# A change to a kernel

A Trainium2 kernel in raw Bass. Each change is traced through the code before it is run; then its result is given, and at the end why.

## The inputs

From the reference program:

~~~python
kernel_name = 'mk_adj_resnorm_d1_adj_r2_15dd5a'
_drawn_inputs = setup_inputs
def setup_inputs(seed: int=0):
    np.random.seed(seed)
    _w = jnp.asarray
    def _rec_inputs():
        import jax
        import jax.numpy as jnp
        _gk = jax.random.key(seed)
        x = -1.394e-06 + 0.9999 * jax.random.normal(jax.random.fold_in(_gk, 1), (4096, 256), jnp.float32)
        _a = jax.random.bernoulli(jax.random.fold_in(_gk, 2), 0.00390625, (4096, 4096))
        _a = jnp.logical_or(_a, jnp.swapaxes(_a, -1, -2))
        _a = jnp.logical_or(_a, jnp.eye(4096, dtype=bool))
        adj = _a
        return (x, adj)
    x, adj = _rec_inputs()
    def _L0_gnn_setup():
        import jax, jax.numpy as jnp
        import numpy as np
        import math
        N = 4096
        D_IN = 256
        LOCAL_D = 256
        GLOBAL_D = 256
        key = jax.random.key(seed)
        ks = jax.random.split(key, 16)
        s = 1.0 / math.sqrt(D_IN)
        adj = jax.random.bernoulli(ks[0], 0.01, (N, N))
        adj = adj | jnp.eye(N, dtype=bool)
        return {'adj_matrix': adj, 'x': jax.random.normal(ks[1], (N, D_IN), jnp.float32), 'masked_x': jax.random.normal(ks[2], (N, D_IN), jnp.float32), 'Wlq': jax.random.normal(ks[3], (D_IN, LOCAL_D), jnp.float32) * s, 'Wlk': jax.random.normal(ks[4], (D_IN, LOCAL_D), jnp.float32) * s, 'Wlv': jax.random.normal(ks[5], (D_IN, D_IN), jnp.float32) * s, 'blv': jax.random.normal(ks[6], (D_IN,), jnp.float32) * 0.01, 'Wgq': jax.random.normal(ks[7], (D_IN, GLOBAL_D), jnp.float32) * s, 'Wgk': jax.random.normal(ks[8], (D_IN, GLOBAL_D), jnp.float32) * s, 'Wgv': jax.random.normal(ks[9], (D_IN, D_IN), jnp.float32) * s, 'bgv': jax.random.normal(ks[10], (D_IN,), jnp.float32) * 0.01, 'Wes': jax.random.normal(ks[11], (D_IN, 1), jnp.float32) * s, 'Wev': jax.random.normal(ks[12], (D_IN, D_IN), jnp.float32) * s, 'bev': jax.random.normal(ks[13], (D_IN,), jnp.float32) * 0.01}
    _L0_gnn_all = _L0_gnn_setup()
    _L0_gnn_in = {k: v for k, v in _L0_gnn_all.items() if k in ('masked_x', 'Wlq', 'Wlk', 'Wlv', 'blv', 'Wgq', 'Wgk', 'Wgv', 'bgv', 'Wes', 'Wev', 'bev')}
    del _L0_gnn_all
    return {'x': x, 'adj': adj, 'L0_gnn_masked_x': _L0_gnn_in['masked_x'], 'L0_gnn_Wlq': _L0_gnn_in['Wlq'], 'L0_gnn_Wlk': _L0_gnn_in['Wlk'], 'L0_gnn_Wlv': _L0_gnn_in['Wlv'], 'L0_gnn_blv': _L0_gnn_in['blv'], 'L0_gnn_Wgq': _L0_gnn_in['Wgq'], 'L0_gnn_Wgk': _L0_gnn_in['Wgk'], 'L0_gnn_Wgv': _L0_gnn_in['Wgv'], 'L0_gnn_bgv': _L0_gnn_in['bgv'], 'L0_gnn_Wes': _L0_gnn_in['Wes'], 'L0_gnn_Wev': _L0_gnn_in['Wev'], 'L0_gnn_bev': _L0_gnn_in['bev']}
def setup_inputs(seed=0):
    import zlib
    import numpy as np
    out = dict(_drawn_inputs(seed))
    spreads = {}
    factors = {'L0_gnn_blv': 8.0,
     'L0_gnn_Wgq': 64.0,
     'L0_gnn_Wgk': 64.0,
     'L0_gnn_Wgv': 64.0,
     'L0_gnn_bgv': 64.0,
     'L0_gnn_Wes': 2.816,
     'L0_gnn_bev': 41.158}
    for name, (base, spread) in spreads.items():
        noise = np.random.default_rng([zlib.crc32(name.encode()), seed]).standard_normal(out[name].shape)
        drawn = base * np.exp(spread * noise) if base else spread * noise
        out[name] = jnp.asarray(drawn.astype(out[name].dtype))
    for name, factor in factors.items():
        out[name] = (out[name] * factor).astype(out[name].dtype)
    return out
~~~

## The kernel

This version passes the check below. Parts that the changes do not touch are left out, as marked.

~~~python
from contextlib import ExitStack
import concourse.bass as bass
from concourse import mybir
from concourse.alu_op_type import AluOpType as ALU
F32 = mybir.dt.float32
F32R = mybir.dt.float32r
U8 = mybir.dt.uint8
ACT = mybir.ActivationFunctionType
AX_X = mybir.AxisListType.X
P = 128
N = 4096
D = 256
C = D // P
TILES = N // P
PAIRS = TILES // 2
KEYS = 512
BLOCKS = N // KEYS
SUB = KEYS // P
PIECES = 4
PIECE = N // PIECES
SCALE = D ** -0.5
# ... lines 22 to 28 stand in the diff
    return not isinstance(i, int) or 0 <= i < PAIRS
def at_least(engine, semaphore, value):
    if not isinstance(value, int) or value > 0:
        engine.wait_ge(semaphore, value)
def keep_apart(engine):
    engine.nop(nofuse=True)
def gnn_resnorm(nc, x, adj, masked_x, wlq, wlk, wlv, blv, wgq, wgk, wgv, bgv, wes, wev, bev, out):
    with ExitStack() as ctx:
        def sb(name, shape, dt, where=ctx):
# ... lines 38 to 75 stand in the diff
        xmean = sb("xmean", [P, C, P], F32, prep)
# ... lines 77 to 97 stand in the diff
        wv_loaded = sem("wv_loaded")
        wg_loaded = sem("wg_loaded")
        x_loaded = [sem(f"x_loaded{k}") for k in range(2)]
        prep_pe = sem("prep_pe")
        prep_dve = sem("prep_dve")
        xt_ready = sem("xt_ready")
# ... lines 104 to 112 stand in the diff
        out_stored = [sem(f"out_stored{k}") for k in range(2)]
        bias_ready = sem("bias_ready")
        s_ready = sem("s_ready")
# ... lines 116 to 120 left out
        pt_hi_ready = sem("pt_hi_ready")
        pt_ready = sem("pt_ready")
        pv_done = sem("pv_done")
# ... lines 124 to 132 stand in the diff
        rden_ready = sem("rden_ready")
        gv_added = sem("gv_added")
        o_used = sem("o_used")
        ev_used = sem("ev_used")
# ... lines 137 to 144 left out
        x_blocks = x.rearrange("(b a p) d -> b p a d", a=SUB, p=P)
# ... lines 146 to 152 left out
        def one_row(b):
            return b.rearrange("(a n) -> a n", a=1)
        @block.sync
        def _(sp):
            def load_x(b, par, i):
                sp.dma_start(x_in[par][:], x_blocks[b]).then_inc(x_loaded[par], 16)
            sp.dma_start(raw["wlq"][:], rows_by_chunk(wlq)).then_inc(wl_loaded, 16)
            sp.dma_start(raw["wlk"][:], rows_by_chunk(wlk)).then_inc(wl_loaded, 16)
# ... lines 161 to 170 stand in the diff
            sp.dma_start(raw["we"][:, :, 0:D], rows_by_chunk(wev)).then_inc(wg_loaded, 16)
            with nc.allow_non_contiguous_dma(reason="one column"):
                sp.dma_start(raw["we"][:, :, D + 1:D + 2], rows_by_chunk(wes)).then_inc(wg_loaded, 16)
            sp.dma_start(bgv_all[:], one_row(bgv).to_broadcast([P, D])).then_inc(wg_loaded, 16)
            with sp.Fori(0, BLOCKS // 2 - 1) as i:
                for par in range(2):
# ... lines 177 to 184 stand in the diff
                if exists(i + 1):
                    at_least(sp, bias_ready, PIECES * (t + 1))
                    sp.dma_start(adj_in[par][:], adj_tiles[t + 2]).then_inc(adj_loaded[par], 16)
                    if par == 0:
# ... lines 189 to 194 stand in the diff
                if exists(i - 1):
                    sp.wait_ge(y_ready, t - 1)
                    sp.dma_start(out_tiles[t - 2], y[par][:]).then_inc(out_stored[par], 16)
# ... lines 198 to 200 left out
            with sp.Fori(1, PAIRS - 1) as i:
# ... lines 202 to 205 left out
                tile(i, 1)
            for par in range(2):
# ... lines 208 to 225 stand in the diff
                    gp.wait_ge(adj_loaded[par], 16 * (i + 1))
                cols = slice(piece * PIECE, (piece + 1) * PIECE)
# ... lines 228 to 235 stand in the diff
            def inverse_deviation(i, par):
                t = 2 * i + par
                gp.wait_ge(mean_ready, t + 1)
                keep_apart(gp)
                gp.tensor_scalar(var_eps[:], mean_var[:, 1:2], EPS, 1.0, ALU.add,
                                 ALU.mult).then_inc(var_ready, 1)
                gp.wait_ge(var_ready, t + 1)
                gp.tensor_tensor(rstd[:], var_eps[:], minus_half[:], ALU.pow).then_inc(rstd_ready, 1)
            def tile(i, par):
                ni, npar = back(i, par, -1)
                fi, fpar = back(i, par, 2)
                if exists(ni):
                    bias(ni, npar, 0)
                    bias(ni, npar, 1)
                if exists(fi):
                    inverse_deviation(fi, fpar)
                if exists(ni):
# ... lines 253 to 258 left out
            with gp.Fori(1, PAIRS - 1) as i:
# ... lines 260 to 265 left out
        def _(pe):
            def three_passes(o, w_hi, w_lo, m_hi, m_lo, start, stop):
                pe.matmul(o, w_hi, m_hi, start=start, stop=False, skip_group_check=True)
                pe.matmul(o, w_hi, m_lo, start=False, stop=False, skip_group_check=True)
                return pe.matmul(o, w_lo, m_hi, start=False, stop=stop, skip_group_check=True)
            def transpose_weight(w, bank):
                for cc in range(C):
                    for r in range(C):
                        last = pe.transpose(ps[:, bank, cc * D + r * P:cc * D + (r + 1) * P],
                                            w[:, r, cc * P:(cc + 1) * P], ident[:])
# ... lines 276 to 312 stand in the diff
                for cc in range(C):
                    for a in range(SUB):
                        last = pe.transpose(ps[:, 2 * par + cc, a * P:(a + 1) * P],
                                            x_in[par][:, a, cc * P:(cc + 1) * P], ident[:])
# ... lines 317 to 372 stand in the diff
                if g % 2 == 0:
                    pe.wait_ge(exp_ready, PIECES * (2 * i + par) + g * PIECES // BLOCKS + 1)
                at_least(pe, pt_ready, u - 1)
                for k in range(SUB):
                    last = pe.transpose(ps[:, T_BANK + g % 2, k * P:(k + 1) * P],
                                        score[par][:, g * KEYS + k * P:g * KEYS + (k + 1) * P],
                                        ident[:])
                last.then_inc(t_ready, 1)
            def weigh_values(i, par, g):
                u = 2 * BLOCKS * i + BLOCKS * par + g
                pe.wait_ge(pt_ready, u + 1)
                if g == 0:
                    at_least(pe, o_used, 2 * i + par - 1)
                for k in range(SUB):
                    chunk = g * SUB + k
                    w = slice(k * P, (k + 1) * P)
                    pe.matmul(ps[:, O_BANK + par, :], pt_hi[g % 2][:, w], val[:, chunk, :],
                              start=(chunk == 0), stop=False, skip_group_check=True)
                    last = pe.matmul(ps[:, O_BANK + par, 0:D], pt_lo[g % 2][:, w], val[:, chunk, 0:D],
# ... lines 392 to 406 stand in the diff
                ti, tpar = back(i, par, 1 if j >= 1 else 2)
                if exists(ti):
                    transpose_weights(ti, tpar, (j - 1) % BLOCKS)
# ... lines 410 to 422 stand in the diff
                        slot(i, par, j)
            pair(0)
# ... lines 425 to 427 left out
            pair(PAIRS)
        @block.scalar
# ... lines 430 to 457 stand in the diff
                    act.wait_ge(max_ready, t + 1)
                    at_least(act, ev_used, t - 1)
                    act.activation(parts[par][:, PIECES:PIECES + 2], ev[par][:, D:D + 2], ACT.Exp,
                                   bias=neg_max[par][:]).then_inc(ge_ready, 1)
                cols = slice(piece * PIECE, (piece + 1) * PIECE)
                act.activation(score[par][:, cols], score[par][:, cols], ACT.Exp,
                               bias=neg_max[par][:],
                               accum_out=parts[par][:, piece:piece + 1]).then_inc(exp_ready, 1)
            def weights_hi(i, par, g):
                u = 2 * BLOCKS * i + BLOCKS * par + g
                act.wait_ge(t_ready, u + 1)
# ... lines 469 to 480 stand in the diff
                    exps(pi, ppar, j)
# ... lines 482 to 494 stand in the diff
            pair(PAIRS - 1)
# ... lines 496 to 520 stand in the diff
                ins.then_inc(prep_dve, 1)
                dve.wait_ge(prep_dve, steps[0])
            def at(mark):
# ... lines 524 to 600 stand in the diff
                if j % 2 == 0:
                    dve.wait_ge(bias_ready, PIECES * (2 * i + par) + j * PIECES // BLOCKS + 1)
                keep_apart(dve)
                mine = score[par][:, j * KEYS:(j + 1) * KEYS]
                dve.tensor_tensor_reduce(mine, ps[:, S_BANK + j % 2, :], mine, 1.0, LOWEST, ALU.add,
                                         ALU.max, ev[par][:, D + 2 + j:D + 3 + j]).then_inc(s_masked, 1)
            def row_max(i, par):
                t = 2 * i + par
                dve.wait_ge(s_masked, BLOCKS * (t + 1))
# ... lines 610 to 615 stand in the diff
                dve.tensor_tensor(pt_lo[g % 2][:], ps[:, T_BANK + g % 2, :],
                                  pt_hi[g % 2][:].bitcast(F32), ALU.subtract).then_inc(pt_ready, 1)
            def finish(i, par, j):
                t = 2 * i + par
                o = ps[:, O_BANK + par, :]
                m_row, x_row = fin_in[par][:, 0, :], fin_in[par][:, 1, :]
                if j == 2:
                    dve.wait_ge(exp_ready, PIECES * (t + 1))
                    dve.tensor_reduce(den[:], parts[par][:], AX_X, ALU.add).then_inc(den_ready, 1)
                    dve.wait_ge(den_ready, t + 1)
                    dve.reciprocal(rden[:], den[:]).then_inc(rden_ready, 1)
                    dve.wait_ge(pv_done, BLOCKS * (t + 1))
                    dve.scalar_tensor_tensor(acc[:], gv[:], parts[par][:, PIECES:PIECES + 1],
                                             o[:, 0:D], ALU.mult, ALU.add).then_inc(gv_added, 1)
                    dve.wait_ge(gv_added, t + 1)
                    dve.tensor_tensor(acc[:], o[:, D:2 * D], acc[:], ALU.add).then_inc(o_used, 1)
                if j == 3:
                    dve.wait_ge(o_used, t + 1)
                    dve.scalar_tensor_tensor(acc[:], ev[par][:, 0:D], parts[par][:, PIECES + 1:PIECES + 2],
                                             acc[:], ALU.mult, ALU.add).then_inc(ev_used, 1)
                    dve.wait_ge(ev_used, t + 1)
                    dve.wait_ge(rden_ready, t + 1)
                    dve.wait_ge(fin_loaded[par], 32 * (i + 1))
                    dve.scalar_tensor_tensor(acc[:], acc[:], rden[:], m_row, ALU.mult,
                                             ALU.max).then_inc(res_ready, 1)
                    dve.wait_ge(res_ready, t + 1)
                    dve.tensor_tensor(acc[:], acc[:], x_row, ALU.add).then_inc(fin_used, 1)
                if j == 4:
                    dve.wait_ge(fin_used, t + 1)
                    dve.bn_stats(stats[:], acc[:]).then_inc(stats_ready, 1)
# ... lines 646 to 648 left out
                if j == 6:
                    dve.wait_ge(rstd_ready, t + 1)
                    at_least(dve, out_stored[par], 16 * i)
# ... lines 652 to 664 stand in the diff
                        row_max(i, par)
# ... lines 666 to 671 stand in the diff
            def pair(i):
                for par in range(2):
                    for j in range(BLOCKS):
                        slot(i, par, j)
            pair(0)
            with dve.Fori(1, PAIRS - 1) as i:
                pair(i)
# ... lines 679 to 690 stand in the diff
    import numpy as _np
    import concourse.bacc as _bacc
# ... lines 693 to 696 left out
    for name in _INS:
        a = _np.ascontiguousarray(inputs[name])
        arrays[f"in_{name}_dram"] = a
        args.append(nc.dram_tensor(f"in_{name}_dram", a.shape, _mybir.dt.from_np(a.dtype), kind="ExternalInput").ap())
    o = nc.dram_tensor("out_0_dram", (N, D), F32, kind="ExternalOutput").ap()
# ... lines 702 to 704 left out
~~~

## The check

Each version is built for the chip and then run in the instruction-level simulator with its race detector on. The run must end, and the outputs must be finite and agree with the reference within bounds. A version can fail by a data race, a semaphore race, a deadlock, NaN or inf, wrong values, a read of memory that it has not written, or a refusal by the build. The simulator fills memory that was never written with NaN and refuses most reads of bytes that still belong to an earlier tile.

## Change 1, to the kernel above

~~~diff
--- before.py
+++ after.py
@@ -22,7 +22,7 @@
 MASKED = 1.0e9
 LOWEST = -3.0e38
 EPS = 1.0e-5
-S_BANK, T_BANK, O_BANK, Q_BANK, E_BANK = 0, 2, 4, 6, 7
+S_BANK, T_BANK, O_BANK, M_BANK, E_BANK = 0, 2, 4, 6, 7
 def back(i, par, n):
     return i - (n + 1 - par) // 2, (par - n) % 2
 def exists(i):
@@ -38,38 +38,34 @@
             return where.enter_context(nc.sbuf_tensor(name, shape, dt))
         def sem(name):
             return ctx.enter_context(nc.semaphore(name))
-        xt_hi = sb("xt_hi", [P, C, N], F32R)
-        xt_lo = sb("xt_lo", [P, C, N], F32R)
+        kt_hi = sb("kt_hi", [P, C, N], F32R)
+        kt_lo = sb("kt_lo", [P, C, N], F32R)
         val = sb("val", [P, N // P, 2 * D], F32R)
         ident = sb("ident", [P, P], F32)
-        a_hi = sb("a_hi", [P, C, D], F32R)
-        a_lo = sb("a_lo", [P, C, D], F32R)
         we_hi = sb("we_hi", [P, C, D + 2], F32R)
         we_lo = sb("we_lo", [P, C, D + 2], F32R)
-        bias_pick = sb("bias_pick", [P, P], F32R)
-        bias_e = sb("bias_e", [P, D + 2], F32R)
+        bev_all = sb("bev_all", [P, D + 2], F32)
         gv = sb("gv", [P, D], F32)
         minus_half = sb("minus_half", [P, 1], F32)
         adj_in = [sb("adj_in0", [P, N], U8)]
         m_in = sb("m_in", [P, 2, D], F32)
-        mt_hi = sb("mt_hi", [P, C, 2 * P], F32R)
-        mt_lo = sb("mt_lo", [P, C, 2 * P], F32R)
-        qt_hi = [sb(f"qt_hi{k}", [P, C, P], F32R) for k in range(2)]
-        qt_lo = [sb(f"qt_lo{k}", [P, C, P], F32R) for k in range(2)]
+        mt_hi = [sb(f"mt_hi{k}", [P, C, P], F32R) for k in range(2)]
+        mt_lo = [sb(f"mt_lo{k}", [P, C, P], F32R) for k in range(2)]
         prep = ExitStack()
-        raw = {k: sb(f"raw_{k}", [P, C, D], F32, prep) for k in ("wlq", "wlk", "wgq", "wgk", "wgv")}
-        wq_t = sb("wq_t", [P, C, D], F32, prep)
-        wk_t = sb("wk_t", [P, C, D], F32, prep)
         x_in = [sb(f"x_in{k}", [P, SUB, D], F32, prep) for k in range(2)]
         xs_hi = [sb(f"xs_hi{k}", [P, C, KEYS], F32R, prep) for k in range(2)]
         xs_lo = [sb(f"xs_lo{k}", [P, C, KEYS], F32R, prep) for k in range(2)]
-        raw["wlv"] = sb("raw_wlv", [P, C, D], F32, prep)
-        raw["we"] = sb("raw_we", [P, C, D + 2], F32, prep)
+        raw = {k: sb(f"raw_{k}", [P, C, D], F32, prep) for k in ("wlq", "wlk", "wlv")}
+        wk_t = sb("wk_t", [P, C, D], F32, prep)
+        a_hi = sb("a_hi", [P, C, D], F32R, prep)
+        a_lo = sb("a_lo", [P, C, D], F32R, prep)
         wv_hi = sb("wv_hi", [P, C, D], F32R, prep)
         wv_lo = sb("wv_lo", [P, C, D], F32R, prep)
-        raw_bias = sb("raw_bias", [P, 2, D], F32, prep)
-        low_bias = sb("low_bias", [P, 2, D], F32R, prep)
-        bias_v = sb("bias_v", [P, D], F32R, prep)
+        blv_all = sb("blv_all", [P, D], F32, prep)
+        v_sum = sb("v_sum", [P, SUB, D], F32, prep)
+        wq_t = sb("wq_t", [P, C, D], F32, prep)
+        raw.update({k: sb(f"raw_{k}", [P, C, D], F32, prep) for k in ("wgq", "wgk", "wgv")})
+        raw["we"] = sb("raw_we", [P, C, D + 2], F32, prep)
         bgv_all = sb("bgv_all", [P, D], F32, prep)
         xsum = sb("xsum", [P, C, BLOCKS], F32, prep)
         xtot = sb("xtot", [P, C], F32, prep)
@@ -77,21 +73,22 @@
         gk = sb("gk", [P, C], F32, prep)
         prep.close()
         score = [sb(f"score{k}", [P, N], F32) for k in range(2)]
-        adj_in.append(sb("adj_in1", [P, N], U8))
-        pt_hi = [sb(f"pt_hi{k}", [P, KEYS], F32R) for k in range(2)]
-        pt_lo = [sb(f"pt_lo{k}", [P, KEYS], F32R) for k in range(2)]
-        fin_in = [sb(f"fin_in{k}", [P, 2, D], F32) for k in range(2)]
         ev = [sb(f"ev{k}", [P, D + 2 + BLOCKS], F32) for k in range(2)]
         neg_max = [sb(f"neg_max{k}", [P, 1], F32) for k in range(2)]
         parts = [sb(f"parts{k}", [P, PIECES + 2], F32) for k in range(2)]
+        adj_in.append(sb("adj_in1", [P, N], U8))
         den = sb("den", [P, 1], F32)
         rden = sb("rden", [P, 1], F32)
-        acc = sb("acc", [P, D], F32)
         stats = sb("stats", [P, 6], F32)
         mean_var = sb("mean_var", [P, 2], F32)
         var_eps = sb("var_eps", [P, 1], F32)
         rstd = sb("rstd", [P, 1], F32)
+        acc = sb("acc", [P, D], F32)
         y = [sb(f"y{k}", [P, D], F32) for k in range(2)]
+        spare = sb("spare", [P, 3 * D], F32)
+        pt_hi = [sb(f"pt_hi{k}", [P, KEYS], F32R) for k in range(2)]
+        pt_lo = [sb(f"pt_lo{k}", [P, KEYS], F32R) for k in range(2)]
+        fin_in = [sb(f"fin_in{k}", [P, 2, D], F32) for k in range(2)]
         ps = ctx.enter_context(nc.psum_tensor("ps", [P, 8, KEYS], F32))
         consts_ready = sem("consts_ready")
         wl_loaded = sem("wl_loaded")
@@ -104,9 +101,12 @@
         xs_hi_ready = sem("xs_hi_ready")
         xs_ready = sem("xs_ready")
         v_ready = sem("v_ready")
+        v_summed = sem("v_summed")
         v_hi_ready = sem("v_hi_ready")
         v_split = sem("v_split")
-        x_stored = sem("x_stored")
+        k_ready = sem("k_ready")
+        k_hi_ready = sem("k_hi_ready")
+        k_split = sem("k_split")
         adj_loaded = [sem(f"adj_loaded{k}") for k in range(2)]
         m_loaded = sem("m_loaded")
         fin_loaded = [sem(f"fin_loaded{k}") for k in range(2)]
@@ -124,9 +124,6 @@
         mt_ready = sem("mt_ready")
         mt_hi_ready = sem("mt_hi_ready")
         mt_split = sem("mt_split")
-        q_ready = sem("q_ready")
-        qt_hi_ready = sem("qt_hi_ready")
-        qt_split = sem("qt_split")
         e_ready = sem("e_ready")
         e_copied = sem("e_copied")
         den_ready = sem("den_ready")
@@ -161,10 +158,8 @@
             sp.dma_start(m_in[:], m_pairs[0]).then_inc(m_loaded, 16)
             load_x(0, 0, 0)
             sp.dma_start(raw["wlv"][:], rows_by_chunk(wlv)).then_inc(wv_loaded, 16)
-            sp.wait_ge(consts_ready, 1)
-            for row in (0, 32):
-                sp.dma_start(raw_bias[row:row + 1, 0, :], one_row(blv)).then_inc(wv_loaded, 16)
-                sp.dma_start(raw_bias[row:row + 1, 1, :], one_row(bev)).then_inc(wv_loaded, 16)
+            sp.dma_start(blv_all[:], one_row(blv).to_broadcast([P, D])).then_inc(wv_loaded, 16)
+            sp.dma_start(bev_all[:, 0:D], one_row(bev).to_broadcast([P, D])).then_inc(wv_loaded, 16)
             load_x(1, 1, 0)
             for name, w in (("wgq", wgq), ("wgk", wgk), ("wgv", wgv)):
                 sp.dma_start(raw[name][:], rows_by_chunk(w)).then_inc(wg_loaded, 16)
@@ -177,8 +172,7 @@
                     sp.wait_ge(xt_ready, 2 * i + par + 1)
                     load_x(2 * i + par + 2, par, i)
             sp.dma_start(adj_in[0][:], adj_tiles[0]).then_inc(adj_loaded[0], 16)
-            sp.wait_ge(prep_pe, PREP_PE)
-            sp.wait_ge(prep_dve, PREP_DVE)
+            sp.wait_ge(v_split, BLOCKS)
             sp.dma_start(adj_in[1][:], adj_tiles[1]).then_inc(adj_loaded[1], 16)
             def tile(i, par):
                 t = 2 * i + par
@@ -189,6 +183,8 @@
                         sp.wait_ge(mt_ready, i + 1)
                         sp.dma_start(m_in[:], m_pairs[i + 1]).then_inc(m_loaded, 16)
                 if exists(i):
+                    if isinstance(i, int) and t == 0:
+                        sp.wait_ge(prep_dve, PREP_DVE)
                     at_least(sp, fin_used, t - 1)
                     sp.dma_start(fin_in[par][:, 0, :], m_tiles[t]).then_inc(fin_loaded[par], 16)
                     sp.dma_start(fin_in[par][:, 1, :], x_tiles[t]).then_inc(fin_loaded[par], 16)
@@ -208,18 +204,12 @@
                 sp.wait_ge(out_stored[par], 16 * PAIRS)
         @block.gpsimd
         def _(gp):
-            gp.memset(raw_bias[:], 0.0).then_inc(consts_ready, 1)
             gp.memset(ident[:], 0.0).then_inc(consts_ready, 1)
-            gp.wait_ge(consts_ready, 2)
+            gp.wait_ge(consts_ready, 1)
             gp.affine_select(out=ident[:], in_=ident[:], compare_op=ALU.not_equal, fill=1.0, base=0,
                              pattern=[[-1, P]], channel_multiplier=1).then_inc(consts_ready, 1)
-            gp.memset(bias_pick[:].bitcast(F32), 0.0).then_inc(consts_ready, 1)
-            gp.memset(bias_v[:].bitcast(F32), 0.0).then_inc(consts_ready, 1)
-            gp.memset(bias_e[:].bitcast(F32), 0.0).then_inc(consts_ready, 1)
             gp.memset(minus_half[:], -0.5).then_inc(consts_ready, 1)
-            gp.wait_ge(consts_ready, 7)
-            for row in (0, 32):
-                gp.memset(bias_pick[row:row + 1, :].bitcast(F32), 1.0).then_inc(consts_ready, 1)
+            gp.memset(bev_all[:, D:D + 2], 0.0).then_inc(consts_ready, 1)
             def bias(i, par, piece):
                 t = 2 * i + par
                 if piece == 0:
@@ -228,8 +218,7 @@
                 if not isinstance(i, int) or i > 0:
                     gp.wait_ge(t_ready, BLOCKS * (t - 2) + (piece + 1) * BLOCKS // PIECES)
                 elif piece == 0 and par == 0:
-                    gp.wait_ge(prep_dve, PREP_DVE)
-                    gp.wait_ge(prep_pe, PREP_PE)
+                    gp.wait_ge(v_split, BLOCKS)
                 keep_apart(gp)
                 gp.tensor_scalar(score[par][:, cols], adj_in[par][:, cols], -1.0, MASKED,
                                  ALU.add, ALU.mult).then_inc(bias_ready, 1)
@@ -276,37 +265,17 @@
                 return last
             def transpose_masked_x(i):
                 pe.wait_ge(m_loaded, 16 * (i + 1))
-                if not isinstance(i, int) or i > 0:
-                    pe.wait_ge(e_copied, 2 * i)
+                at_least(pe, mt_split, 2 * i)
                 for cc in range(C):
                     for a in range(2):
-                        last = pe.transpose(ps[:, E_BANK, cc * D + a * P:cc * D + (a + 1) * P],
+                        last = pe.transpose(ps[:, M_BANK, cc * D + a * P:cc * D + (a + 1) * P],
                                             m_in[:, a, cc * P:(cc + 1) * P], ident[:])
                 last.then_inc(mt_ready, 1)
-            def queries(i):
-                pe.wait_ge(mt_split, i + 1)
-                if not isinstance(i, int) or i > 0:
-                    pe.wait_ge(qt_split, 2 * i)
-                for oc in range(C):
-                    for cc in range(C):
-                        cols = slice(oc * P, (oc + 1) * P)
-                        last = three_passes(ps[:, Q_BANK, oc * D:(oc + 1) * D], a_hi[:, cc, cols],
-                                            a_lo[:, cc, cols], mt_hi[:, cc, :], mt_lo[:, cc, :],
-                                            cc == 0, cc == C - 1)
-                last.then_inc(q_ready, 1)
-            pe.wait_ge(consts_ready, 9)
+            pe.wait_ge(consts_ready, 2)
             pe.wait_ge(wl_loaded, 32)
-            transpose_weight(raw["wlq"], 0)
-            transpose_weight(raw["wlk"], 1).then_inc(prep_pe, 1)
+            transpose_weight(raw["wlq"], 4)
+            transpose_weight(raw["wlk"], 5).then_inc(prep_pe, 1)
             transpose_masked_x(0)
-            pe.wait_ge(prep_dve, DVE_WT)
-            for r in range(C):
-                for cc in range(C):
-                    last = pe.matmul(ps[:, 2, r * D:(r + 1) * D], wq_t[:, cc, r * P:(r + 1) * P],
-                                     wk_t[:, cc, :], start=(cc == 0), stop=(cc == C - 1))
-            last.then_inc(prep_pe, 1)
-            pe.wait_ge(prep_dve, DVE_A)
-            queries(0)
             def x_transpose(b, par, i):
                 pe.wait_ge(x_loaded[par], 16 * (i + 1))
                 at_least(pe, xs_ready, b - 1)
@@ -317,56 +286,78 @@
                 last.then_inc(xt_ready, 1)
             def values(b, par):
                 pe.wait_ge(xs_ready, b + 1)
-                pe.wait_ge(v_split, b)
+                at_least(pe, v_summed, b)
                 for a in range(SUB):
-                    o = ps[:, O_BANK + 2 * par + a // 2, (a % 2) * D:(a % 2 + 1) * D]
+                    o = ps[:, O_BANK + a // 2, (a % 2) * D:(a % 2 + 1) * D]
                     rows = slice(a * P, (a + 1) * P)
                     for cc in range(C):
-                        three_passes(o, xs_hi[par][:, cc, rows], xs_lo[par][:, cc, rows],
-                                     wv_hi[:, cc, :], wv_lo[:, cc, :], cc == 0, False)
-                    last = pe.matmul(o, bias_pick[:], bias_v[:], start=False, stop=True,
-                                     skip_group_check=True)
+                        last = three_passes(o, xs_hi[par][:, cc, rows], xs_lo[par][:, cc, rows],
+                                            wv_hi[:, cc, :], wv_lo[:, cc, :], cc == 0, cc == C - 1)
                 last.then_inc(v_ready, 1)
+            def keys(b, par):
+                at_least(pe, k_split, b)
+                for oc in range(C):
+                    for cc in range(C):
+                        cols = slice(oc * P, (oc + 1) * P)
+                        last = three_passes(ps[:, M_BANK + oc, :], a_hi[:, cc, cols], a_lo[:, cc, cols],
+                                            xs_hi[par][:, cc, :], xs_lo[par][:, cc, :], cc == 0,
+                                            cc == C - 1)
+                last.then_inc(k_ready, 1)
+            x_transpose(0, 0, 0)
+            pe.wait_ge(prep_dve, DVE_WT)
+            for r in range(C):
+                for cc in range(C):
+                    last = pe.matmul(ps[:, 7, r * D:(r + 1) * D], wk_t[:, cc, r * P:(r + 1) * P],
+                                     wq_t[:, cc, :], start=(cc == 0), stop=(cc == C - 1))
+            last.then_inc(prep_pe, 1)
             pe.wait_ge(prep_dve, DVE_WV)
-            pe.wait_ge(qt_split, 2)
-            x_transpose(0, 0, 0)
+            x_transpose(1, 1, 0)
+            values(0, 0)
+            pe.wait_ge(prep_dve, DVE_A)
+            pe.wait_ge(mt_split, 2)
+            keys(0, 0)
             with pe.Fori(0, BLOCKS // 2 - 1) as i:
-                x_transpose(2 * i + 1, 1, i)
-                values(2 * i, 0)
                 x_transpose(2 * i + 2, 0, i + 1)
                 values(2 * i + 1, 1)
-            x_transpose(BLOCKS - 1, 1, BLOCKS // 2 - 1)
-            values(BLOCKS - 2, 0)
+                keys(2 * i + 1, 1)
+                x_transpose(2 * i + 3, 1, i + 1)
+                values(2 * i + 2, 0)
+                keys(2 * i + 2, 0)
             values(BLOCKS - 1, 1)
-            pe.wait_ge(wg_loaded, 16 * 6)
-            pe.wait_ge(v_split, BLOCKS + 1)
-            transpose_weight(raw["wgq"], 2).then_inc(prep_pe, 1)
-            pe.wait_ge(prep_dve, DVE_MEAN)
-            for oc in range(C):
-                for cc in range(C):
-                    pe.matmul(ps[:, 4, oc:oc + 1], raw["wgk"][:, cc, oc * P:(oc + 1) * P],
-                              xmean[:, cc, 0:1], start=(cc == 0), stop=(cc == C - 1))
-            for cc in range(C):
-                last = pe.matmul(ps[:, 5, 0:D], xmean[:, cc, :], raw["wgv"][:, cc, :],
-                                 start=(cc == 0), stop=(cc == C - 1))
-            last.then_inc(prep_pe, 1)
-            pe.wait_ge(prep_dve, DVE_GK)
-            for oc in range(C):
-                for cc in range(C):
-                    last = pe.matmul(ps[:, 6, oc:oc + 1], wq_t[:, cc, oc * P:(oc + 1) * P],
-                                     gk[:, cc:cc + 1], start=(cc == 0), stop=(cc == C - 1))
-            last.then_inc(prep_pe, 1)
-            pe.wait_ge(prep_dve, PREP_DVE)
+            keys(BLOCKS - 1, 1)
+            def global_key(j):
+                if j == 0:
+                    pe.wait_ge(wg_loaded, 16 * 6)
+                    transpose_weight(raw["wgq"], 2)
+                    pe.wait_ge(prep_dve, DVE_MEAN)
+                    pe.wait_ge(v_split, BLOCKS)
+                    for oc in range(C):
+                        for cc in range(C):
+                            pe.matmul(ps[:, 4, oc:oc + 1], raw["wgk"][:, cc, oc * P:(oc + 1) * P],
+                                      xmean[:, cc, 0:1], start=(cc == 0), stop=(cc == C - 1))
+                    for cc in range(C):
+                        last = pe.matmul(ps[:, 5, 0:D], xmean[:, cc, :], raw["wgv"][:, cc, :],
+                                         start=(cc == 0), stop=(cc == C - 1))
+                    last.then_inc(prep_pe, 1)
+                if j == 2:
+                    pe.wait_ge(prep_dve, DVE_GK)
+                    for oc in range(C):
+                        for cc in range(C):
+                            last = pe.matmul(ps[:, 3, oc:oc + 1], wq_t[:, cc, oc * P:(oc + 1) * P],
+                                             gk[:, cc:cc + 1], start=(cc == 0), stop=(cc == C - 1))
+                    last.then_inc(prep_pe, 1)
             def scores(i, par, j):
                 s = 2 * BLOCKS * i + BLOCKS * par + j
                 if j == 0:
-                    pe.wait_ge(qt_split, 2 * i + par + 1)
+                    pe.wait_ge(mt_split, 2 * i + par + 1)
+                if isinstance(i, int) and i == 0 and par == 0:
+                    pe.wait_ge(k_split, BLOCKS)
                 at_least(pe, s_masked, s - 1)
                 for cc in range(C):
-                    keys = slice(j * KEYS, (j + 1) * KEYS)
-                    last = three_passes(ps[:, S_BANK + j % 2, :], qt_hi[par][:, cc, :],
-                                        qt_lo[par][:, cc, :], xt_hi[:, cc, keys],
-                                        xt_lo[:, cc, keys], cc == 0, cc == C - 1)
+                    block_keys = slice(j * KEYS, (j + 1) * KEYS)
+                    last = three_passes(ps[:, S_BANK + j % 2, :], mt_hi[par][:, cc, :],
+                                        mt_lo[par][:, cc, :], kt_hi[:, cc, block_keys],
+                                        kt_lo[:, cc, block_keys], cc == 0, cc == C - 1)
                 last.then_inc(s_ready, 1)
             def transpose_weights(i, par, g):
                 u = 2 * BLOCKS * i + BLOCKS * par + g
@@ -392,15 +383,14 @@
                                      start=False, stop=(chunk == N // P - 1), skip_group_check=True)
                 last.then_inc(pv_done, 1)
             def self_values(i, par):
-                pe.wait_ge(mt_split, i + 1)
+                if isinstance(i, int) and i == 0 and par == 0:
+                    pe.wait_ge(prep_dve, PREP_DVE)
                 at_least(pe, e_copied, 2 * i + par)
-                rows = slice(par * P, (par + 1) * P)
-                o = ps[:, E_BANK, 0:D + 2]
                 for cc in range(C):
-                    three_passes(o, mt_hi[:, cc, rows], mt_lo[:, cc, rows], we_hi[:, cc, :],
-                                 we_lo[:, cc, :], cc == 0, False)
-                pe.matmul(o, bias_pick[:], bias_e[:], start=False, stop=True,
-                          skip_group_check=True).then_inc(e_ready, 1)
+                    last = three_passes(ps[:, E_BANK, 0:D + 2], mt_hi[par][:, cc, :],
+                                        mt_lo[par][:, cc, :], we_hi[:, cc, :], we_lo[:, cc, :],
+                                        cc == 0, cc == C - 1)
+                last.then_inc(e_ready, 1)
             def slot(i, par, j):
                 if exists(i):
                     scores(i, par, j)
@@ -410,13 +400,12 @@
                 vi, vpar = back(i, par, 1 if j >= 2 else 2)
                 if exists(vi):
                     weigh_values(vi, vpar, (j - 2) % BLOCKS)
+                if isinstance(i, int) and i == 0 and par == 0:
+                    global_key(j)
                 if j == 4 and exists(i):
                     self_values(i, par)
-                if par == 1 and exists(i) and exists(i + 1):
-                    if j == 5:
-                        transpose_masked_x(i + 1)
-                    if j == 6:
-                        queries(i + 1)
+                if par == 1 and j == 5 and exists(i) and exists(i + 1):
+                    transpose_masked_x(i + 1)
             def pair(i):
                 for par in range(2):
                     for j in range(BLOCKS):
@@ -430,28 +419,32 @@
         def _(act):
             def x_hi(b, par):
                 act.wait_ge(xt_ready, b + 1)
-                at_least(act, v_ready, b - 1)
+                at_least(act, k_ready, b - 1)
                 for cc in range(C):
-                    act.activation(xs_hi[par][:, cc, :], ps[:, 2 * par + cc, :], ACT.Copy,
-                                   accum_out=xsum[:, cc, bass.ds(b, 1)])
-                act.activation(xt_hi[:, :, bass.ds(b * KEYS, KEYS)], ps[:, 2 * par:2 * par + 2, :],
-                               ACT.Copy).then_inc(xs_hi_ready, 1)
+                    last = act.activation(xs_hi[par][:, cc, :], ps[:, 2 * par + cc, :], ACT.Copy,
+                                          accum_out=xsum[:, cc, bass.ds(b, 1)])
+                last.then_inc(xs_hi_ready, 1)
             def v_hi(b, par):
-                act.wait_ge(v_ready, b + 1)
-                act.activation(val[:, bass.ds(b * SUB, SUB), 0:D],
-                               ps[:, O_BANK + 2 * par:O_BANK + 2 * par + 2, :].rearrange(
-                                   "p b (a n) -> p (b a) n", a=2),
+                act.wait_ge(v_summed, b + 1)
+                act.activation(val[:, bass.ds(b * SUB, SUB), 0:D], v_sum[:],
                                ACT.Copy).then_inc(v_hi_ready, 1)
-            act.wait_ge(consts_ready, 9)
+            def k_hi(b, par):
+                act.wait_ge(k_ready, b + 1)
+                act.activation(kt_hi[:, :, bass.ds(b * KEYS, KEYS)], ps[:, M_BANK:M_BANK + 2, :],
+                               ACT.Copy).then_inc(k_hi_ready, 1)
             x_hi(0, 0)
+            x_hi(1, 1)
+            v_hi(0, 0)
+            k_hi(0, 0)
             with act.Fori(0, BLOCKS // 2 - 1) as i:
-                x_hi(2 * i + 1, 1)
-                v_hi(2 * i, 0)
                 x_hi(2 * i + 2, 0)
                 v_hi(2 * i + 1, 1)
-            x_hi(BLOCKS - 1, 1)
-            v_hi(BLOCKS - 2, 0)
+                k_hi(2 * i + 1, 1)
+                x_hi(2 * i + 3, 1)
+                v_hi(2 * i + 2, 0)
+                k_hi(2 * i + 2, 0)
             v_hi(BLOCKS - 1, 1)
+            k_hi(BLOCKS - 1, 1)
             def exps(i, par, piece):
                 t = 2 * i + par
                 if piece == 0:
@@ -469,12 +462,6 @@
                 at_least(act, pv_done, u - 1)
                 act.activation(pt_hi[g % 2][:], ps[:, T_BANK + g % 2, :],
                                ACT.Copy).then_inc(pt_hi_ready, 1)
-            def copy_self_values(i, par):
-                t = 2 * i + par
-                act.wait_ge(e_ready, t + 1)
-                at_least(act, ev_used, t - 1)
-                act.activation(ev[par][:, 0:D + 2], ps[:, E_BANK, 0:D + 2],
-                               ACT.Copy).then_inc(e_copied, 1)
             def slot(i, par, j):
                 pi, ppar = back(i, par, 1)
                 if j < PIECES and exists(pi):
@@ -482,13 +469,10 @@
                 ti, tpar = back(i, par, 1 if j >= 1 else 2)
                 if exists(ti):
                     weights_hi(ti, tpar, (j - 1) % BLOCKS)
-                if j == 4 and exists(i):
-                    copy_self_values(i, par)
             def pair(i):
                 for par in range(2):
                     for j in range(BLOCKS):
                         slot(i, par, j)
-            act.wait_ge(prep_dve, PREP_DVE)
             pair(0)
             with act.Fori(1, PAIRS - 1) as i:
                 pair(i)
@@ -496,25 +480,16 @@
             pair(PAIRS)
         @block.vector
         def _(dve):
-            def split_masked_x(i):
-                both = ps[:, E_BANK, :].rearrange("p (c n) -> p c n", c=C)
+            def split_masked_x(i, par):
+                t = 2 * i + par
+                mine = ps[:, M_BANK, :].rearrange("p (c n) -> p c n", c=C)[:, :, par * P:(par + 1) * P]
                 dve.wait_ge(mt_ready, i + 1)
                 if not isinstance(i, int) or i > 0:
-                    dve.wait_ge(e_ready, 2 * i)
-                dve.tensor_copy(mt_hi[:], both).then_inc(mt_hi_ready, 1)
-                dve.wait_ge(mt_hi_ready, i + 1)
-                dve.tensor_tensor(mt_lo[:], both, mt_hi[:].bitcast(F32),
+                    dve.wait_ge(s_ready, BLOCKS * (t - 1))
+                dve.tensor_copy(mt_hi[par][:], mine).then_inc(mt_hi_ready, 1)
+                dve.wait_ge(mt_hi_ready, t + 1)
+                dve.tensor_tensor(mt_lo[par][:], mine, mt_hi[par][:].bitcast(F32),
                                   ALU.subtract).then_inc(mt_split, 1)
-            def split_queries(i, par):
-                t = 2 * i + par
-                mine = ps[:, Q_BANK, :].rearrange("p (c n) -> p c n", c=C)[:, :, par * P:(par + 1) * P]
-                dve.wait_ge(q_ready, i + 1)
-                if not isinstance(i, int) or i > 0:
-                    dve.wait_ge(s_ready, BLOCKS * (t - 1))
-                dve.tensor_copy(qt_hi[par][:], mine).then_inc(qt_hi_ready, 1)
-                dve.wait_ge(qt_hi_ready, t + 1)
-                dve.tensor_tensor(qt_lo[par][:], mine, qt_hi[par][:].bitcast(F32),
-                                  ALU.subtract).then_inc(qt_split, 1)
             steps = [0]
             def step(ins):
                 steps[0] += 1
@@ -524,77 +499,80 @@
                 assert steps[0] == mark, (steps[0], mark)
             two = "p (c n) -> p c n"
             dve.wait_ge(prep_pe, 1)
-            step(dve.tensor_copy(wq_t[:], ps[:, 0, :].rearrange(two, c=C)))
-            step(dve.tensor_copy(wk_t[:], ps[:, 1, :].rearrange(two, c=C)))
+            step(dve.tensor_copy(wq_t[:], ps[:, 4, :].rearrange(two, c=C)))
+            step(dve.tensor_copy(wk_t[:], ps[:, 5, :].rearrange(two, c=C)))
             at(DVE_WT)
-            split_masked_x(0)
+            dve.wait_ge(wv_loaded, 16 * 3)
+            step(dve.tensor_copy(wv_hi[:], raw["wlv"][:]))
+            step(dve.tensor_tensor(wv_lo[:], raw["wlv"][:], wv_hi[:].bitcast(F32), ALU.subtract))
+            at(DVE_WV)
+            def x_lo(b, par):
+                dve.wait_ge(xs_hi_ready, b + 1)
+                dve.tensor_tensor(xs_lo[par][:], ps[:, 2 * par:2 * par + 2, :],
+                                  xs_hi[par][:].bitcast(F32), ALU.subtract).then_inc(xs_ready, 1)
+            def v_add(b):
+                dve.wait_ge(v_ready, b + 1)
+                at_least(dve, v_split, b)
+                dve.tensor_tensor(v_sum[:].rearrange("p (b a) n -> p b a n", a=2),
+                                  ps[:, O_BANK:O_BANK + 2, :].rearrange("p b (a n) -> p b a n", a=2),
+                                  blv_all[:].unsqueeze(1).unsqueeze(1).to_broadcast([P, 2, 2, D]),
+                                  ALU.add).then_inc(v_summed, 1)
+            def v_lo(b):
+                dve.wait_ge(v_hi_ready, b + 1)
+                chunks = bass.ds(b * SUB, SUB)
+                dve.tensor_tensor(val[:, chunks, D:2 * D], v_sum[:], val[:, chunks, 0:D].bitcast(F32),
+                                  ALU.subtract).then_inc(v_split, 1)
+            def k_lo(b):
+                dve.wait_ge(k_hi_ready, b + 1)
+                cols = bass.ds(b * KEYS, KEYS)
+                dve.tensor_tensor(kt_lo[:, :, cols], ps[:, M_BANK:M_BANK + 2, :],
+                                  kt_hi[:, :, cols].bitcast(F32), ALU.subtract).then_inc(k_split, 1)
+            x_lo(0, 0)
             dve.wait_ge(prep_pe, 2)
-            a_psum = ps[:, 2, :].rearrange(two, c=C)
+            a_psum = ps[:, 7, :].rearrange(two, c=C)
             step(dve.tensor_scalar(a_hi[:], a_psum, SCALE, None, ALU.mult))
             step(dve.scalar_tensor_tensor(a_lo[:], a_psum, SCALE, a_hi[:].bitcast(F32), ALU.mult,
                                           ALU.subtract))
             at(DVE_A)
-            dve.wait_ge(wv_loaded, 16 * 5)
-            step(dve.tensor_copy(wv_hi[:], raw["wlv"][:]))
-            step(dve.tensor_tensor(wv_lo[:], raw["wlv"][:], wv_hi[:].bitcast(F32), ALU.subtract))
-            dve.wait_ge(consts_ready, 9)
-            step(dve.tensor_copy(low_bias[32:33, :, :], raw_bias[32:33, :, :]))
-            for n, b in ((0, bias_v), (1, bias_e)):
-                step(dve.tensor_copy(b[0:1, 0:D], raw_bias[0:1, n, :]))
-                step(dve.tensor_tensor(b[32:33, 0:D], raw_bias[32:33, n, :],
-                                       low_bias[32:33, n, :].bitcast(F32), ALU.subtract))
-            at(DVE_WV)
-            split_queries(0, 0)
-            split_queries(0, 1)
-            dve.memset(gk[:], 0.0).then_inc(v_split, 1)
-            def x_lo(b, par):
-                dve.wait_ge(xs_hi_ready, b + 1)
-                at_least(dve, x_stored, b - 1)
-                dve.tensor_tensor(xs_lo[par][:], ps[:, 2 * par:2 * par + 2, :],
-                                  xs_hi[par][:].bitcast(F32), ALU.subtract).then_inc(xs_ready, 1)
-            def x_store(b, par):
-                dve.wait_ge(xs_ready, b + 1)
-                dve.tensor_copy(xt_lo[:, :, bass.ds(b * KEYS, KEYS)],
-                                xs_lo[par][:].bitcast(F32)).then_inc(x_stored, 1)
-            def v_lo(b, par):
-                dve.wait_ge(v_hi_ready, b + 1)
-                chunks = bass.ds(b * SUB, SUB)
-                dve.tensor_tensor(val[:, chunks, D:2 * D],
-                                  ps[:, O_BANK + 2 * par:O_BANK + 2 * par + 2, :].rearrange(
-                                      "p b (a n) -> p (b a) n", a=2),
-                                  val[:, chunks, 0:D].bitcast(F32), ALU.subtract).then_inc(v_split, 1)
-            x_lo(0, 0)
-            x_store(0, 0)
+            split_masked_x(0, 0)
+            split_masked_x(0, 1)
+            x_lo(1, 1)
+            v_add(0)
+            v_lo(0)
+            k_lo(0)
             with dve.Fori(0, BLOCKS // 2 - 1) as i:
-                x_lo(2 * i + 1, 1)
-                x_store(2 * i + 1, 1)
-                v_lo(2 * i, 0)
                 x_lo(2 * i + 2, 0)
-                x_store(2 * i + 2, 0)
-                v_lo(2 * i + 1, 1)
-            x_lo(BLOCKS - 1, 1)
-            x_store(BLOCKS - 1, 1)
-            v_lo(BLOCKS - 2, 0)
-            v_lo(BLOCKS - 1, 1)
-            step(dve.tensor_reduce(xtot[:], xsum[:], AX_X, ALU.add))
-            for cc in range(C):
-                step(dve.tensor_scalar(xmean[:, cc, :], xtot[:, cc:cc + 1].to_broadcast([P, P]),
-                                       1.0 / N, None, ALU.mult))
-            at(DVE_MEAN)
-            dve.wait_ge(prep_pe, 3)
-            step(dve.tensor_copy(wq_t[:], ps[:, 2, :].rearrange(two, c=C)))
-            dve.wait_ge(prep_pe, 4)
-            step(dve.tensor_copy(gk[:], ps[:, 4, 0:C]))
-            at(DVE_GK)
-            step(dve.tensor_tensor(gv[:], ps[:, 5, 0:D], bgv_all[:], ALU.add))
-            for cc in range(C):
-                dve.wait_ge(wg_loaded, 16 * 6)
-            dve.wait_ge(prep_pe, 5)
-            step(dve.tensor_scalar(raw["we"][:, :, D:D + 1], ps[:, 6, 0:C].rearrange(
-                "p (c n) -> p c n", n=1), SCALE, None, ALU.mult))
-            step(dve.tensor_copy(we_hi[:], raw["we"][:]))
-            step(dve.tensor_tensor(we_lo[:], raw["we"][:], we_hi[:].bitcast(F32), ALU.subtract))
-            at(PREP_DVE)
+                v_add(2 * i + 1)
+                v_lo(2 * i + 1)
+                k_lo(2 * i + 1)
+                x_lo(2 * i + 3, 1)
+                v_add(2 * i + 2)
+                v_lo(2 * i + 2)
+                k_lo(2 * i + 2)
+            v_add(BLOCKS - 1)
+            v_lo(BLOCKS - 1)
+            k_lo(BLOCKS - 1)
+            def global_key(j):
+                if j == 0:
+                    step(dve.tensor_reduce(xtot[:], xsum[:], AX_X, ALU.add))
+                    for cc in range(C):
+                        step(dve.tensor_scalar(xmean[:, cc, :], xtot[:, cc:cc + 1].to_broadcast([P, P]),
+                                               1.0 / N, None, ALU.mult))
+                    at(DVE_MEAN)
+                if j == 1:
+                    dve.wait_ge(prep_pe, 3)
+                    step(dve.tensor_copy(wq_t[:], ps[:, 2, :].rearrange(two, c=C)))
+                    step(dve.tensor_copy(gk[:], ps[:, 4, 0:C]))
+                    at(DVE_GK)
+                    step(dve.tensor_tensor(gv[:], ps[:, 5, 0:D], bgv_all[:], ALU.add))
+                if j == 3:
+                    dve.wait_ge(prep_pe, 4)
+                    step(dve.tensor_scalar(raw["we"][:, :, D:D + 1], ps[:, 3, 0:C].rearrange(
+                        "p (c n) -> p c n", n=1), SCALE, None, ALU.mult))
+                    step(dve.tensor_copy(we_hi[:], raw["we"][:]))
+                    step(dve.tensor_tensor(we_lo[:], raw["we"][:], we_hi[:].bitcast(F32),
+                                           ALU.subtract))
+                    at(PREP_DVE)
             def mask_scores(i, par, j):
                 s = 2 * BLOCKS * i + BLOCKS * par + j
                 dve.wait_ge(s_ready, s + 1)
@@ -610,6 +588,12 @@
                 dve.wait_ge(e_copied, t + 1)
                 dve.tensor_reduce(neg_max[par][:], ev[par][:, D:], AX_X, ALU.max,
                                   negate=True).then_inc(max_ready, 1)
+            def add_self_bias(i, par):
+                t = 2 * i + par
+                dve.wait_ge(e_ready, t + 1)
+                at_least(dve, ev_used, t - 1)
+                dve.tensor_tensor(ev[par][:, 0:D + 2], ps[:, E_BANK, 0:D + 2], bev_all[:],
+                                  ALU.add).then_inc(e_copied, 1)
             def weights_lo(i, par, g):
                 u = 2 * BLOCKS * i + BLOCKS * par + g
                 dve.wait_ge(pt_hi_ready, u + 1)
@@ -652,13 +636,12 @@
                     dve.tensor_scalar(y[par][:], acc[:], mean_var[:, 0:1], rstd[:], ALU.subtract,
                                       ALU.mult).then_inc(y_ready, 1)
             def slot(i, par, j):
-                if par == 1 and exists(i) and exists(i + 1):
-                    if j == 6:
-                        split_masked_x(i + 1)
-                    if j == 7:
-                        split_queries(i + 1, 0)
-                if par == 0 and exists(i) and j == 1 and not (isinstance(i, int) and i == 0):
-                    split_queries(i, 1)
+                if isinstance(i, int) and i == 0 and par == 0:
+                    global_key(j)
+                if par == 1 and j == 7 and exists(i) and exists(i + 1):
+                    split_masked_x(i + 1, 0)
+                if par == 0 and j == 1 and exists(i) and not (isinstance(i, int) and i == 0):
+                    split_masked_x(i, 1)
                 if exists(i):
                     mask_scores(i, par, j)
                     if j == BLOCKS - 1:
@@ -666,6 +649,8 @@
                 ti, tpar = back(i, par, 1 if j >= 1 else 2)
                 if exists(ti):
                     weights_lo(ti, tpar, (j - 1) % BLOCKS)
+                if j == 5 and exists(i):
+                    add_self_bias(i, par)
                 fi, fpar = back(i, par, 2)
                 if exists(fi):
                     finish(fi, fpar, j)
@@ -679,12 +664,11 @@
             pair(PAIRS - 1)
             pair(PAIRS)
 DVE_WT = 2
-DVE_A = 4
-DVE_WV = 11
-DVE_MEAN = 14
-DVE_GK = 16
-PREP_DVE = 20
-PREP_PE = 5
+DVE_WV = 4
+DVE_A = 6
+DVE_MEAN = 9
+DVE_GK = 11
+PREP_DVE = 15
 _INS = ['x', 'adj', 'L0_gnn_masked_x', 'L0_gnn_Wlq', 'L0_gnn_Wlk', 'L0_gnn_Wlv', 'L0_gnn_blv',
         'L0_gnn_Wgq', 'L0_gnn_Wgk', 'L0_gnn_Wgv', 'L0_gnn_bgv', 'L0_gnn_Wes', 'L0_gnn_Wev', 'L0_gnn_bev']
 def kernel(**inputs):
~~~

### Trace

1. The hunks in order.
- `Q_BANK` is renamed `M_BANK` (6).
- SBUF: `kt_*` replaces `xt_*`; `mt_*` becomes per parity; `a_*`, `blv_all` and `v_sum` go into `prep`; `bev_all` is new; the `prep` order changes.
- The tensors after `prep.close()` are reordered and `spare` is added.
- New semaphores `v_summed` and `k_*`; `x_stored`, `q_ready` and `qt_*` are removed.
- SP: broadcast bias loads; `adj_in[1]` waits `v_split` 8; the first `fin_in` load waits `PREP_DVE`.
- GpSimd: four `consts_ready` increments; the first `bias` waits `v_split` 8.
- PE: weights into banks 4 and 5, masked x into 6, A into 7, `values` into 4 and 5, `keys` into 6 and 7, `global_key` inside tile 0.
- ACT: `v_hi` reads `v_sum`, `k_hi` is new, `copy_self_values` and the `PREP_DVE` wait are removed.
- DVE: `v_add`, `k_lo`, `global_key`, `add_self_bias`, and new step marks.

2. Space per partition. Persistent: 65536 + 65536 + 512 + 4128 + 1032 + 1024 + 4 + 4096 + 2048 + 4096 = 148012 bytes. `prep` takes 58464 and the later tensors slightly less. The total of 206476 stands against about 212992 usable, a margin above 6 KiB.

3. Step marks. 2 copies (`DVE_WT` 2), 2 `wv` steps (4), 2 `a` steps (6), reduce plus 2 means (9), 2 copies (11), `gv` (12), 3 `we` steps (15). Every constant agrees. `prep_pe` counts transposes 1, A 2, `global_key(0)` 3, `global_key(2)` 4, which matches the DVE waits. `wv_loaded` has three DMAs and the wait is for 48.

4. Constants. Does `pe.wait_ge(consts_ready, 2)` mean `ident` is finished? The increments are the memset (1), `affine_select` (2), `minus_half` (3) and `bev_all` (4). The Trainium skill's page "GPSIMD Engine Reference" says an instruction completes when all eight cores are done, and warns that consecutive Pool instructions are no barrier between cores. The wait can only be trusted if these completions come in order, so this stays a lesser suspicion. `bev_all[:, D:D + 2]` reaches `add_self_bias` only through the later `bias_ready` wait in `mask_scores`, on the same footing.

5. Prep pipeline, first trips. `values(0, 0)` writes banks 4 and 5 after `pe.wait_ge(prep_dve, DVE_WV)`, which follows the `wq_t` and `wk_t` copies out of those banks. `keys(0, 0)` writes 6 and 7 after `DVE_A` (bank 7 read) and `mt_split` 2 (bank 6 read). Both reuses are closed.

6. Middle and last trips. For b = 3, `x_hi` waits `xt_ready` 4 and `k_ready` 2, so `keys(1, 1)` has finished with `xs_hi[1]`. `values(3)` waits `v_summed` 3, `v_add(3)` waits `v_split` 3 before rewriting `v_sum`, and `keys(3)` waits `k_split` 3. `k_lo` follows `k_hi_ready`, so ACT and DVE never read banks 6 and 7 together. For i = 2, `x_transpose(7, 1, 3)` waits `x_loaded[1]` 64, the fourth load. Each wait names work that stands earlier on its engine, so no cycle forms.

7. Overlay of `prep` and the later tensors. `prep.close()` frees the range, and the later tensors reuse it in allocation order, apart from small padding. Offsets in `prep`:
- `x_in` 0–8192, `xs_hi[0]` 8192–12288, `xs_hi[1]` 12288–16384
- `xs_lo[0]` 16384–20480, `xs_lo[1]` 20480–24576
- raw weights and `wk_t` to 32768
- `a_hi` 32768–34816, `a_lo` 34816–36864, `wv_hi` to 38912, `wv_lo` to 40960
- `blv_all` to 41984, `v_sum` to 46080, then `wq_t` and the global weights

Offsets after the close: `score[0]` 0–16384, `score[1]` 16384–32768, two `ev` of 1064 bytes to 34896, `neg_max` and `parts` to about 34950, `adj_in[1]` about 34950–39050, `pt_hi[0]` from about 45250.

8. The `adj_in[1]` load. It overwrites most of `a_lo` and `wv_hi`. Its only new guard is `sp.wait_ge(v_split, BLOCKS)`; the waits on `PREP_PE` and `PREP_DVE` were removed. What does `v_split` 8 imply? `v_lo(7)` waits `v_hi_ready` 8, `v_hi(7)` waits `v_summed` 8, `v_add(7)` waits `v_ready` 8. That covers `values(7, 1)`, the last reader of `wv_hi`. The last reader of `a_lo` is `keys(BLOCKS - 1, 1)`, through `a_lo[:, cc, cols]`, and it is issued after `values(BLOCKS - 1, 1)`. Its completion is `k_ready` 8, awaited only by `k_hi(7)`, which stands after `v_hi(7)` on ACT; `k_lo(7)` stands after `v_lo(7)` on DVE. SP's other waits reach `xt_ready` 6 at most. So the DMA write into these bytes has no order against PE's reads of `a_lo` in `keys(7, 1)`. This is a data race, missing its edge on every schedule.

9. The first `bias`. `gp.wait_ge(v_split, BLOCKS)` guards piece 0 of tile 0, and pieces 1 to 3 with i = 0 carry no wait of their own. Piece 3 writes `score[0]` columns 3072–4096, bytes 12288–16384, which are `xs_hi[1]`, read by `keys(7, 1)`. Piece 1 of `score[1]` covers `xs_lo[1]`, read by the same matmuls, and its guard `adj_loaded[1]` also traces back only to `v_split` 8. The lines that call the first `bias` pieces are left out. The printed `bias` gives the same gap as step 8, and these offsets need no padding assumption.

10. Global weights under `pt_*` and `fin_in`. The first `pt_hi` write waits `t_ready` 1, which follows `exp_ready`, `max_ready`, `e_copied` and `e_ready`; `self_values(0, 0)` waits `PREP_DVE` before `e_ready`. `fin_in` has its own `sp.wait_ge(prep_dve, PREP_DVE)`. `ev` lies over `a_hi`, but its first write follows `s_ready` 1, behind `pe.wait_ge(k_split, BLOCKS)`. These three hold.

11. `global_key` banks. Bank 2 is written after `scores(0, 0, 0)` has waited `k_split` 8, later than `x_lo(7)`. Banks 4 and 5 wait `v_split` 8. Bank 3 is read at DVE j = 3, before any weight transpose of tile 0, by the chain of step 10. PE needs `DVE_MEAN` from DVE slot 0 and `DVE_GK` from slot 1, and DVE issues both ahead of its `mask_scores` there.

12. Main loop. `transpose_masked_x(1)` waits `mt_split` 2, and `transpose_masked_x(2)` waits 4, reached by `split_masked_x(1, 1)` at j = 1. `split_masked_x(1, 0)` has t = 2 and waits `s_ready` 8, after `scores(0, 0, 7)`, which PE issues later than `self_values(0, 0)`; matmuls complete in program order by the page "TensorE: Matmul & The Clock Gate". `add_self_bias` waits `e_ready` and `ev_used`, and runs at j = 5, before `row_max` at j = 7.

13. Operands and values. `v_add`, `k_lo` and `add_self_bias` each take one PSUM input. The product `wk_t`ᵀ·`wq_t` gives Wk·Wqᵀ, so `keys` forms Wq·Wkᵀ·xᵀ, and `scores` contracts it with masked xᵀ as required.

14. Weighing. Steps 8 and 9 lack an ordering edge on every schedule, at the end of the prep phase. The suspicion of step 4 would come earlier but is only possible. The forecast is a data race between `keys(7, 1)` and the writes released by `v_split` 8.

Verdict before the run: it fails with a data race (chance of passing: 7 in 100).

### Result

The version failed with a data race.

~~~text
RaceCondition: Single-core race (core 0)
WRITE(adj_in1) without proper synchronization with prior op READ(a_lo) which is PE instruction #359, but this WRITE is only synchronized with PE instructions through #356. The current op is SDMA packets on HWDGE queue of SP (qSPDynamicHW) engines 0,1,2,3,4,5,6,7,8,9,10,11,12,13,14,15 (#21 on engine 0).
Prior Instruction I-575 :  PE Matmult out=[dt.float32@ps_set+3072:[[4096, 128], [1, 512]]] in=[dt.float32r@xs_hi1_set:[[1024, 128], [1, 512]], dt.float32r@a_lo_set:[[512, 128], [1, 128]]] start_tensor_calc=False stop_tensor_calc=False tile_size=(128, 128) tile_position=(0, 0) 
Current Instruction I-95 :  SP DMACopy wait:S[v_split]>=8 out=[dt.uint8@adj_in1_set:[[4096, 128], [1, 4096]]] in=[dt.uint8@in_adj_dram_set+524288:[[4096, 128], [1, 4096]]] queue=qSPDynamicHW mode=Copy oob_is_err=True cce_op=AluOpType.bypass single_packet=False ant_dge_precooked=True  update:S[adj_loaded1]+=16
~~~

## Trying a fix

Step 8 found this fault: `v_split` 8 releases I-95 over `a_lo`, while the read I-575 (PE #359, bank 6, `xs_hi1`) belongs to `keys(BLOCKS - 1, 1)`; order reaches only #356. Step 9's `bias` guard repeats the slip. Both need `k_split` 8, which follows `k_ready` 8.

~~~diff
--- before.py
+++ after.py
@@ -173,5 +173,5 @@
                     load_x(2 * i + par + 2, par, i)
             sp.dma_start(adj_in[0][:], adj_tiles[0]).then_inc(adj_loaded[0], 16)
-            sp.wait_ge(v_split, BLOCKS)
+            sp.wait_ge(k_split, BLOCKS)
             sp.dma_start(adj_in[1][:], adj_tiles[1]).then_inc(adj_loaded[1], 16)
             def tile(i, par):
@@ -219,5 +219,5 @@
                     gp.wait_ge(t_ready, BLOCKS * (t - 2) + (piece + 1) * BLOCKS // PIECES)
                 elif piece == 0 and par == 0:
-                    gp.wait_ge(v_split, BLOCKS)
+                    gp.wait_ge(k_split, BLOCKS)
                 keep_apart(gp)
                 gp.tensor_scalar(score[par][:, cols], adj_in[par][:, cols], -1.0, MASKED,
~~~

`k_lo(7)` raises `k_split` to 8 after `k_hi(7)` has waited for `k_ready` 8, so all PE reads of `a_lo`, `xs_hi` and `xs_lo` have ended; `v_lo(7)` stands earlier on DVE. `k_lo` needs neither `adj_in[1]` nor `bias`, so no cycle forms. Counts and space stay unchanged. The remaining risk is a hidden fault in the `global_key` steps or the main loop, which the first run never reached; steps 10 to 12 make that unlikely. Chance of passing: 84 in 100.

The patched version passed the check.

The pass confirms the two `k_split` waits together; neither hunk was tested alone, and the patched version was not run on a chip. The patch cures the fault with the missing edge and keeps the new layout. It gives up the overlap of the last `keys` with the `adj_in[1]` load and the first `bias` pieces. Pieces 0 and 1 of `score[0]` cover only `x_in`, so the `k_split` wait could stand at piece 2 if another wait, such as `xt_ready` 8, held those two pieces behind the last `x_transpose`. That version was not run.

## Why change 1 failed

The deciding rule is the one that the message applies: a DMA's write must be synchronized with every prior read of its bytes by a compute instruction. The kernel before the change kept `a_lo` outside `prep`, and both the `adj_in[1]` load and the first `bias` waited on `PREP_PE` and `PREP_DVE`.

The Trainium skill's page "Trainium Architecture — The Big Picture" calls unsynchronized access to the same memory a real hazard, so a chip could read adjacency bytes as `a_lo` if the DMA lands early (not run).

The trace in hindsight. Step 8 decided it and holds: the pair it names is the pair in the message. Step 9's second place, the `bias` writes over `xs_hi[1]` and `xs_lo[1]`, is not in the message; the patched version moves that wait too. Step 4's doubt about `consts_ready` 2 did not trip the checker in either version, which settles nothing about the chip. Step 7 assumed reuse in allocation order, which the message bears out for `adj_in1` over `a_lo`. Step 9 rested on left-out calls to `bias`, step 12 partly on left-out lines.

To carry over. When a change moves tensors into a scope that is closed and reused, lay out the old and new offsets, and check that each first write into the reused bytes is ordered, directly or through other waits, after the last reads and writes of the old tensor. A stage added at the end of the pipeline, as `keys` after `values`, changes which semaphore that is.
